# A change to a kernel

A Trainium2 kernel in raw Bass. Each change is traced through the code before it is run; then its result is given, and at the end why.

## The kernel

This version passes the check below. Parts that the changes do not touch are left out, as marked.

~~~python
import numpy as np
import concourse.bass as bass
from concourse import mybir
from contextlib import ExitStack
F32 = mybir.dt.float32
BF16 = mybir.dt.bfloat16
F32R = mybir.dt.float32r
I16 = mybir.dt.int16
ACT = mybir.ActivationFunctionType
ALU = mybir.AluOpType
AX_X = mybir.AxisListType.X
P = 128
B, T, D = 8, 100, 512
N = B * T
C = D // P
HALF = N // 2
TC = 361
S = 16
# ... lines 19 to 27 left out
PARAM_AT, _at = {}, 0
for _name, _w in PARAM_WIDTHS.items():
    PARAM_AT[_name] = _at
    _at += _w
NPARAM = _at
class Core:
# ... lines 34 to 38 left out
    def release(self):
        self.nc.clear_and_free_semaphores(self.held)
        self.nc.all_engine_barrier()
        self.held = []
def layer_norm(nc, core, tag, src, dst, eps, affine=None, fetch=None):
    QUARTER = N // 4
    with ExitStack() as ctx:
# ... lines 46 to 48 left out
        spare = ctx.enter_context(nc.sbuf_tensor(f"{tag}_spare", [P, 1], F32))
        mean_ready, cen_ready, sq_ready, var_ready, std_ready, inv_ready, scaled = (core.sem(f"{tag}_{n}") for n in (
            "mean_ready", "cen_ready", "sq_ready", "var_ready", "std_ready", "inv_ready", "scaled"))
        block = ctx.enter_context(nc.Block())
# ... lines 53 to 98 left out
class HalfNorm:
    def __init__(self, core, tag, src, dst, eps, mean_bank, var_banks, sem=None, row_sums=()):
        self.row_sums = row_sums
        self.core, self.src, self.dst, self.eps = core, src, dst, eps
# ... lines 103 to 166 left out
    def invert(self, dve, u, i):
        tok = self.tok(u, i)
        dve.wait_ge(self.std_ready, 2 * u + i + 1)
        dve.reciprocal(self.std[:, tok], self.std[:, tok]).then_inc(self.inv_ready, 1)
# ... lines 171 to 179 left out
def mixer_stage(nc, core, a, fetch):
    X = core.X
    with ExitStack() as ctx:
        def sb(name, shape, dt=F32):
            return ctx.enter_context(nc.sbuf_tensor(f"mix_{name}", shape, dt))
# ... lines 185 to 200 left out
        block = ctx.enter_context(nc.Block())
# ... lines 202 to 296 left out
        def _(act):
            act.dma_start(decay[:, :], a["mix_A"]).then_inc(sem["decay_in"], 16)
            act.dma_start(core.params[:, :], a["params"]).then_inc(sem["params_in"], 16)
# ... lines 300 to 392 left out
G = 8
TF_PIECE = 2 * C * F // (G * B)
# ... lines 395 to 398 left out
PARTS = 5
# ... lines 400 to 403 left out
CTX_SLOTS = 2
# ... lines 405 to 409 left out
def norm_quantise_stage(nc, core, a, tokens, w_raw, weights, w_vi, w_vt, early_in, ring_in, values, block):
    X, psum = core.X, core.psum
# ... lines 412 to 416 left out
    with ExitStack() as ctx:
        def sb(name, shape, dt=F32):
            return ctx.enter_context(nc.sbuf_tensor(f"nq_{name}", shape, dt))
# ... lines 420 to 424 left out
        edge = sb("edge", [P, C, B])
        w_sum, w_mean = sb("w_sum", [P, C, 6]), sb("w_mean", [P, C, 6])
        y, m = sb("y", [P, 2, C, HALF], BF16), sb("m", [P, 2, C, HALF], BF16)
        gain, shift, spare = sb("gain", [P, 4, C]), sb("shift", [P, 4, C]), sb("spare", [P, 1])
        stage = sb("stage", [P, STAGES, D])
# ... lines 430 to 437 stand in the diff
        def quarter_of(q):
            return slice(q * QUARTER, (q + 1) * QUARTER)
        def spread(t):
# ... lines 441 to 444 left out
        def _(sp):
            sp.dma_start(third[:, :, :], a["context"][2]).then_inc(ring_in[2], 16)
            for u, (b, i) in enumerate(V_UNITS):
                sp.wait_ge(S_["v_out"], u + 1)
                first = int(i == 2)
                sp.dma_start(values[b, i, first:rows_of(u)], stage[first:rows_of(u), u % STAGES, :]).then_inc(v_saved[u % STAGES], 16)
                if i == 2 and b + 3 != B:
                    sp.wait_ge(S_["edge"], b + 1)
                    if b + 3 < B:
                        sp.dma_start(slots[b % 3], a["context"][b + 3]).then_inc(ring_in[b % 3], 16)
                    else:
                        sp.dma_start(slots[b % 3], a["context"][b % 3]).then_inc(early_in["first_contexts"][b % 3], 16)
            u = len(V_UNITS)
            sp.wait_ge(S_["v_out"], u + 1)
            sp.dma_start(values[:, 2, 0, :], last_stage).then_inc(early_in["last_rows_saved"], 16)
# ... lines 460 to 462 left out
        def _(pe):
# ... lines 464 to 466 left out
            def value_unit(u):
# ... lines 468 to 471 left out
                if u >= RING:
                    pe.wait_ge(S_["v_out"], u - RING + 1)
# ... lines 474 to 478 left out
                mm.then_inc(S_["v_mm"], 1)
# ... lines 480 to 486 left out
            pe.wait_ge(S_["v_out"], u - RING + 1)
            pe.wait_ge(S_["edge"], B)
            for k in range(C):
                mm = pe.matmul(psum[0:B, 4 + u % RING, :], edge[:, k, :], w_vi[:, k, :],
                               start=(k == 0), stop=(k == C - 1))
            mm.then_inc(S_["v_mm"], 1)
        @block.scalar
# ... lines 494 to 500 stand in the diff
                                              scale=core.param("v_in", k))
                    last.then_inc(S_["w_scaled"], 1)
                    act.wait_ge(S_["w_scaled"], j + 1)
                    act.activation(weights.v3[:, 0, 0], w_raw[:, :, V_COL:V_COL + P], ACT.Copy).then_inc(S_["w_hi"], 1)
                    return
                own = slice(PART_COL[j], PART_COL[j] + P)
                for k in range(C):
                    last = act.activation(w_raw[:, k, own], w_raw[:, k, own], ACT.Identity, scale=core.param(PART_IN[j], k),
                                          bias=w_mean[:, k, PART_COL[j] // P:PART_COL[j] // P + 1])
                last.then_inc(S_["w_scaled"], 1)
                act.wait_ge(S_["w_scaled"], j + 1)
                act.activation(weights.two[:, 0, j], w_raw[:, :, own], ACT.Copy).then_inc(S_["w_hi"], 1)
# ... lines 513 to 519 stand in the diff
                for c in range(C):
                    last = act.activation(work[:, c, half_of(j % 2)], cen[:, c, half_of(h)], ACT.Identity,
                                          scale=gain[:, n, c:c + 1], bias=shift[:, n, c:c + 1])
                last.then_inc(S_["scaled"], 1)
            def values_out(u):
                act.wait_ge(S_["v_mm"], u + 1)
                if u == len(V_UNITS):
                    act.wait_ge(S_["quantised"], len(units))
                elif u >= STAGES:
                    act.wait_ge(v_saved[u % STAGES], 16 * (u // STAGES))
                act.activation(last_stage if u == len(V_UNITS) else stage[0:rows_of(u), u % STAGES, :], psum[0:rows_of(u), 4 + u % RING, :],
                               ACT.Copy).then_inc(S_["v_out"], 1)
# ... lines 532 to 550 left out
                    scale_weights(scale_weights_after[u])
                if u in scale_inputs_after:
                    scale_inputs(scale_inputs_after[u])
        @block.vector
# ... lines 555 to 562 stand in the diff
                    last = dve.scalar_tensor_tensor(w_mean[:, :, h], w_sum[:, :, h], -1.0 / P, core.params[:, at:at + C],
                                                    ALU.mult, ALU.mult)
                last.then_inc(S_["w_mean"], 1)
            def split_weights(j):
                dve.wait_ge(S_["w_hi"], j + 1)
                if j == PARTS:
                    wv = w_raw[:, :, V_COL:V_COL + P]
                    dve.tensor_tensor(wv, wv, weights.v3[:, 0, 0], ALU.subtract).then_inc(S_["v_rest"], 1)
                    dve.wait_ge(S_["v_rest"], 1)
                    dve.tensor_copy(weights.v3[:, 0, 1], wv).then_inc(S_["v_mid"], 1)
                    return
                dve.tensor_tensor(weights.two[:, 1, j], w_raw[:, :, PART_COL[j]:PART_COL[j] + P], weights.two[:, 0, j],
                                  ALU.subtract).then_inc(S_["w_lo"], 1)
            def norm_twice(h):
                dve.wait_ge(S_["all_ready"], h + 1)
                dve.reciprocal(all_inv[:, half_of(h)], all_std[:, half_of(h)]).then_inc(S_["inv_ready"], 1)
# ... lines 579 to 582 left out
            def quantise(j):
# ... lines 584 to 586 left out
                dve.wait_ge(S_["scaled"], j + 1)
                dve.tensor_scalar(y[:, r], t, FP8_MAX, -FP8_MAX, ALU.min, ALU.max).then_inc(S_["clip_done"], 1)
                dve.wait_ge(S_["clip_done"], j + 1)
                dve.tensor_scalar(m[:, r].bitcast(I16), y[:, r].bitcast(I16), EXPONENT_BITS, None,
                                  ALU.bitwise_and).then_inc(S_["exponent"], 1)
                dve.wait_ge(S_["exponent"], j + 1)
                dve.tensor_scalar(m[:, r], m[:, r], FP8_MIN_NORMAL, ROUND, ALU.max, ALU.mult).then_inc(S_["magic"], 1)
                dve.wait_ge(S_["magic"], j + 1)
                dve.tensor_tensor(t, y[:, r], m[:, r], ALU.add).then_inc(S_["summed"], 1)
                dve.wait_ge(S_["summed"], j + 1)
                dve.tensor_tensor(tokens(n)[:, :, half_of(h)], t, m[:, r], ALU.subtract).then_inc(S_["quantised"], 1)
            def residual(h):
                dve.wait_ge(S_["one_ready"], h + 1)
                dve.reciprocal(one_std[:, half_of(h)], one_std[:, half_of(h)]).then_inc(S_["one_inv"], 1)
                dve.wait_ge(S_["one_inv"], h + 1)
                dve.tensor_tensor(one_std[:, half_of(h)], one_std[:, half_of(h)], all_std[:, half_of(h)],
                                  ALU.mult).then_inc(S_["ratio"], 1)
                dve.wait_ge(S_["ratio"], h + 1)
# ... lines 605 to 608 left out
                    done, 1)
                dve.wait_ge(done, 2 * h + 1)
                dve.tensor_tensor(work[:, 0, half_of(h)], work[:, 0, half_of(h)], work[:, 1, half_of(h)], ALU.add).then_inc(
                    done, 1)
# ... lines 613 to 623 stand in the diff
                mean = psum[:, q // 2, (q % 2) * QUARTER:(q % 2 + 1) * QUARTER]
                dve.tensor_tensor(cen[:, :, quarter_of(q)], X[:, :, quarter_of(q)], spread(mean), ALU.subtract).then_inc(
                    S_["cen_ready"], 1)
            for h in range(2):
# ... lines 628 to 639 left out
        def _(pool):
            for b in range(B):
                pool.wait_ge(ring_in[b % 3], 16 * (b // 3 + 1))
                pool.tensor_copy(edge[:, :, b], slots[b % 3][:, :, TILES[2][0]]).then_inc(S_["edge"], 1)
            pool.wait_ge(S_["v_mid"], 1)
            pool.tensor_tensor(weights.v3[:, 0, 2], w_raw[:, :, V_COL:V_COL + P], weights.v3[:, 0, 1], ALU.subtract).then_inc(
                S_["v_low"], 1)
    return {"v_saved": v_saved, **{n: S_[n] for n in ("v_out", "quantised", "w_lo", "v_low")}}
def grouped_attention(nc, core, a, xqf, xqv, w_raw, weights, kv_raw, o_raw, yf, abs_sums, tern, last_rows_saved,
                      first_contexts, std_rows, quant, block):
    X, psum, ctxT, nrm, two, v3 = core.X, core.psum, core.ctx, tern.nrm, weights.two, weights.v3
    R2 = TILES[2][1]
    with ExitStack() as ctx:
        def sb(name, shape, dt=F32):
            return ctx.enter_context(nc.sbuf_tensor(f"qa_{name}", shape, dt))
# ... lines 655 to 665 left out
        w_sum, w_mean = sb("w_sum", [P, C]), sb("w_mean", [P, C])
# ... lines 667 to 679 left out
        S_ = {n: core.sem(f"qa_{n}") for n in (
            "measured",
            "w_in", "kv_in", "o_in", "sm_in", "scales",
            "w_sum", "w_mean", "w_scaled", "w_hi", "w_lo", "v_scaled", "v_hi", "v_rest", "v_mid", "v_low",
            "o_hi", "o_lo", "rsm_ready", "row_scale_in",
            "unit_mm", "raw_ready", "sq_ready", "hi_ready", "lo_ready", "var_mm", "rows_std", "inv_ready", "inv_saved", "inv_in",
            "scaled", "heads_ready", "v_mm", "v_out",
            "ctx_mm", "ctx_st", "stats_ready", "sd_ready", "recip_done",
            "rs_ready", "ctx_nrm", "tx_mm", "tx_out",
            "s_mm", "nm_ready", "exp_done", "rsum_ready", "prob_ready", "pt_mm",
            "pt_out_act", "pt_out_dve", "o_mm", "o_read", "y_clip", "y_exp", "y_magic", "y_sum",
            "catq_ready", "proj_mm", "proj_out")}
        def steps(step):
            for g in range(G):
# ... lines 694 to 698 left out
        UNITS = 2 * G * PARTS
# ... lines 700 to 717 left out
        def ends_half(n):
            return n % 4 == 3 and n + 1 < G * B
        def part_made(n, since):
            g, j = (n - since) // B, (n - since) % B
            return (g + 1, j) if n >= since and j <= PARTS and g + 1 < G else None
        @block.sync
        def _(sp):
# ... lines 725 to 728 left out
            def load(g, slot):
                if g == 0:
                    sp.dma_start(w_raw[:, :, :], a["qa_w"][1]).then_inc(S_["w_in"], 16)
                if not early(g, 1):
                    sp.wait_ge(S_["o_lo"], g * 4)
                sp.dma_start(o_raw[:, :, :], a["qa_o"][g]).then_inc(S_["o_in"], 16)
                if g + 1 < G:
                    sp.wait_ge(S_["ctx_mm"], max(1, g * B))
                    sp.dma_start(kv_raw[:, 1 - slot], a["qa_kv"][g + 1]).then_inc(S_["kv_in"], 16)
                    load_smooth(g + 1)
            def inverse_rows(m):
                sp.wait_ge(S_["inv_ready"], m + 1)
                sp.dma_start(std_rows[m], rows[:, (m % 4) * T:(m % 4 + 1) * T]).then_inc(S_["inv_saved"], 16)
                sp.wait_ge(S_["inv_saved"], 16 * m + 16)
                if m:
                    sp.wait_ge(S_["scaled"], m)
                sp.dma_start(inv[:, :, :], std_rows[m].unsqueeze(0).broadcast_to([P, PARTS, T])).then_inc(S_["inv_in"], 16)
            def step(g, s, b, n):
                if b == 0:
                    load(g, s)
                if n + 1 < G * B:
                    inverse_rows(n + 1)
                if n + 2 < G * B:
                    sp.wait_ge(S_["ctx_mm"], n + 1)
                    sp.dma_start(ctxT[:, n % 2], a["context"][(n + 2) % B]).then_inc(ctx_in[n % 2], 16)
                if b == 7 and g + 2 < G:
                    sp.wait_ge(S_["w_lo"], (g + 1) * PARTS)
                    sp.wait_ge(S_["v_low"], g + 1)
                    sp.dma_start(w_raw[:, :, :], a["qa_w"][g + 2]).then_inc(S_["w_in"], 16)
            sp.wait_ge(quant["v_low"], 1)
            sp.dma_start(row_scale[:, :], a["qa_wsc"]).then_inc(S_["row_scale_in"], 16)
            sp.dma_start(kv_raw[:, 0], a["qa_kv"][0]).then_inc(S_["kv_in"], 16)
            load_smooth(0)
            sp.wait_ge(last_rows_saved, 16)
            inverse_rows(0)
            steps(step)
            sp.wait_ge(S_["kv_in"], 16 * G)
            sp.wait_ge(S_["w_lo"], (G - 1) * PARTS)
            sp.wait_ge(S_["v_low"], G - 1)
            for j in range(tern.LEAD):
                tern.fetch(sp, a, j, tern.first[:, j, :])
        @block.tensor
        def _(pe):
            ident = core.ident
            def project_unit(u, chunks=range(C)):
                h, j = half_and_part(u)
                bank = bank_of(u)
                if chunks[0] == 0:
                    if h >= 2:
                        pe.wait_ge(S_["w_lo"], (h // 2 - 1) * PARTS + j + 1)
# ... lines 779 to 785 left out
                if chunks[-1] == C - 1:
                    mm.then_inc(S_["unit_mm"], 1)
# ... lines 788 to 798 left out
            def project_values(g, s, b, n):
                if b == 0 and g:
                    pe.wait_ge(S_["v_low"], g)
                if n:
                    pe.wait_ge(S_["v_out"], n)
# ... lines 804 to 807 left out
                mm.then_inc(S_["v_mm"], 1)
            def project_context(g, s, b, n):
# ... lines 810 to 813 left out
                if n < CTX_SLOTS:
                    pe.wait_ge(first_contexts[n], 16)
                else:
                    pe.wait_ge(ctx_in[n % 2], 16 * (n // 2))
                for i, (t0, rows) in enumerate(TILES):
                    if i == 2:
                        pe.wait_ge(S_["v_out"], n + 1)
# ... lines 821 to 824 left out
                mm.then_inc(S_["ctx_mm"], 1)
# ... lines 826 to 850 left out
            def weigh_values(b, n):
# ... lines 852 to 857 left out
                mm.then_inc(S_["o_mm"], 1)
            def project_out(g, quad, c, u, bank=4):
                if quad == 0:
                    pe.wait_ge(S_["o_lo"], g * 4 + c + 1)
                if c == 0:
                    pe.wait_ge(S_["catq_ready"], u + 4)
                if not early(u, 1) and bank == 4:
                    pe.wait_ge(S_["proj_out"], u)
# ... lines 866 to 869 left out
                mm.then_inc(S_["proj_mm"], 1)
# ... lines 871 to 922 left out
        def _(act):
# ... lines 924 to 936 left out
            def heads_out(n):
# ... lines 938 to 1037 left out
        def _(dve):
            def unit_out(u):
                h, j = half_and_part(u)
                dve.wait_ge(S_["unit_mm"], u + 1)
                if h >= 2:
                    dve.wait_ge(S_["scaled"], 4 * (h - 1))
# ... lines 1044 to 1053 left out
            def invert_rows(m):
                dve.wait_ge(S_["rows_std"], m // 4 + 1)
                own = rows[:, (m % 4) * T:(m % 4 + 1) * T]
                dve.reciprocal(own, own).then_inc(S_["inv_ready"], 1)
            def mean_of_weights(n):
# ... lines 1059 to 1066 left out
                dve.reduce_sum(w_sum[:, :], w_raw[:, :, own], AX_X).then_inc(S_["w_sum"], 1)
                dve.wait_ge(S_["w_sum"], u + 1)
                dve.scalar_tensor_tensor(w_mean[:, :], w_sum[:, :], -1.0 / P, core.params[:, at:at + C], ALU.mult,
                                         ALU.mult).then_inc(S_["w_mean"], 1)
            def low_weights(n):
# ... lines 1072 to 1075 left out
                if j == PARTS:
                    wv = w_raw[:, :, V_COL:V_COL + P]
                    dve.wait_ge(S_["v_hi"], g)
                    dve.tensor_tensor(wv, wv, v3[:, g % 2, 0], ALU.subtract).then_inc(S_["v_rest"], 1)
                    dve.wait_ge(S_["v_rest"], g)
                    dve.tensor_copy(v3[:, g % 2, 1], wv).then_inc(S_["v_mid"], 1)
                    return
                dve.wait_ge(S_["w_hi"], (g - 1) * PARTS + j + 1)
                dve.tensor_tensor(two[:, 1, j], w_raw[:, :, PART_COL[j]:PART_COL[j] + P], two[:, 0, j],
                                  ALU.subtract).then_inc(S_["w_lo"], 1)
            def split_o(g, c):
                if c == 0:
                    dve.wait_ge(S_["o_in"], g * 16 + 16)
                if not early(g, 1):
                    dve.wait_ge(S_["proj_mm"], (g - 1) * B + 5 + c)
                dve.tensor_copy(o2[:, 0, :, c * P:(c + 1) * P], o_raw[:, :, c * P:(c + 1) * P]).then_inc(S_["o_hi"], 1)
            def smooth_root(g, slot):
                dve.wait_ge(S_["sm_in"], g * 16 + 16)
                dve.reciprocal(rsm[:, slot, :], smooth[:, :]).then_inc(S_["rsm_ready"], 1)
            def values_out(b, n):
                dve.wait_ge(S_["v_mm"], n + 1)
                dve.tensor_scalar(v[:, b % 2, :], psum[0:T, 1, 256:256 + P], core.param("wv_scale")[0:T], None,
                                  ALU.mult).then_inc(S_["v_out"], 1)
            def context_stats(n):
                dve.wait_ge(S_["ctx_mm"], n + 1)
# ... lines 1101 to 1107 left out
            def normalise_keys(n):
                dve.wait_ge(S_["sd_ready"], n + 1)
                dve.reciprocal(sd[:, :], sd[:, :]).then_inc(S_["recip_done"], 1)
# ... lines 1111 to 1113 left out
            def maxima(n):
                dve.wait_ge(S_["s_mm"], n + 1)
                dve.reduce_max(nm[:, 0:2], psum[0:T, 6:8, 0:TC], AX_X, negate=True)
                dve.reduce_max(nm[:, 2:4], psum[0:T, 6:8, TC:TC + T], AX_X, negate=True).then_inc(S_["nm_ready"], 1)
            def normalise_probs(n):
                dve.wait_ge(S_["exp_done"], n + 1)
                dve.reciprocal(rsum[:, :], sums[:, :]).then_inc(S_["rsum_ready"], 1)
# ... lines 1121 to 1131 left out
            def read_out(g, s, b, n):
                if b == 0:
                    dve.wait_ge(S_["rsm_ready"], g + 1)
                dve.wait_ge(S_["o_mm"], n + 1)
                dve.tensor_tensor(yf[:, :, :], psum[:, 6, 0:4 * T].rearrange("p (j t) -> p j t", t=T),
                                  rsm[:, s, :].unsqueeze(2).broadcast_to([P, 4, T]), ALU.mult).then_inc(S_["o_read"], 1)
            def quantise(n):
                if not early(n, 1):
                    dve.wait_ge(S_["catq_ready"], n)
                dve.wait_ge(S_["o_read"], n + 1)
                dve.tensor_scalar(yb[:, :, :], yf[:, :, :], FP8_MAX, -FP8_MAX, ALU.min, ALU.max).then_inc(S_["y_clip"], 1)
# ... lines 1143 to 1148 left out
            def add_out(quad, c, u, bank=4):
                dve.wait_ge(S_["proj_mm"], u + 1)
                xs = X[:, c, quad * HALF:(quad + 1) * HALF]
                dve.scalar_tensor_tensor(xs, psum[:, bank, 0:HALF], out_scale[:, :], xs, ALU.mult, ALU.add).then_inc(
                    S_["proj_out"], 1)
            def step(g, s, b, n):
# ... lines 1155 to 1164 left out
                if n + 1 < G * B:
# ... lines 1166 to 1184 left out
                if b == B - 1 and g + 1 < G:
                    smooth_root(g + 1, 1 - s)
            dve.wait_ge(quant["v_out"], len(V_UNITS))
            for saved in quant["v_saved"]:
                dve.wait_ge(saved, 16 * (len(V_UNITS) // len(quant["v_saved"])))
# ... lines 1190 to 1203 left out
            dve.wait_ge(last_rows_saved, 16)
# ... lines 1205 to 1207 left out
            def thresholds():
                scale, half = core.scale, core.half
                dve.wait_ge(tern.all_sum, 1)
                dve.tensor_scalar(scale[:, :], psum[:, 4, 0:2], 1.0 / (D * F), 1e-8, ALU.mult, ALU.max).then_inc(
                    tern.scale_ready, 1)
                dve.wait_ge(tern.scale_ready, 1)
                for i in range(2):
                    for sign in range(2):
                        dve.tensor_scalar(half[:, 2 * i + sign:2 * i + sign + 1], scale[:, i:i + 1], 0.5 - sign, None,
                                          ALU.mult).then_inc(tern.half_ready, 1)
            steps(step)
            last = G * B - 1
# ... lines 1220 to 1224 left out
            dve.wait_ge(S_["measured"], G * B)
            dve.reduce_sum(core.total[:, :], abs_sums[:, :].rearrange("p (w n) -> p w n", w=2), AX_X).then_inc(tern.totalled, 2)
            probs_out(last)
            read_out(G - 1, 1, B - 1, last)
# ... lines 1229 to 1238 left out
        def _(pool):
            def scale_heads(n):
# ... lines 1241 to 1245 left out
                pool.tensor_tensor(heads[:, :, :], raw[:, h % 2, :, (n % 4) * T:(n % 4 + 1) * T], inv[:, :, :],
                                   ALU.mult).then_inc(S_["scaled"], 1)
# ... lines 1248 to 1255 left out
            def low_values(n):
                made = part_made(n, 2)
                if made and made[1] == PARTS:
                    g = made[0]
                    pool.wait_ge(S_["v_mid"], g)
                    pool.tensor_tensor(v3[:, g % 2, 2], w_raw[:, :, V_COL:V_COL + P], v3[:, g % 2, 1],
                                       ALU.subtract).then_inc(S_["v_low"], 1)
            def low_o(g, c):
                cols = slice(c * P, (c + 1) * P)
                pool.wait_ge(S_["o_hi"], g * 4 + c + 1)
                pool.tensor_tensor(o2[:, 1, :, cols], o_raw[:, :, cols], o2[:, 0, :, cols],
                                   ALU.subtract).then_inc(S_["o_lo"], 1)
            def round_off(b, n):
                pool.wait_ge(S_["y_magic"], n + 1)
                pool.tensor_tensor(yt[:, :, :], yb[:, :, :], ym[:, :, :], ALU.add).then_inc(S_["y_sum"], 1)
                if not early(n, B):
                    pool.wait_ge(S_["proj_mm"], n - b % 4 - 4)
                pool.wait_ge(S_["y_sum"], n + 1)
                pool.tensor_tensor(catq[b // 4][:, :, (b % 4) * T:(b % 4 + 1) * T], yt[:, :, :], ym[:, :, :],
                                   ALU.subtract).then_inc(S_["catq_ready"], 1)
# ... lines 1276 to 1282 left out
                for u in behind(n):
                    low_squares(u)
                if b >= C:
                    low_o(g, b - C)
# ... lines 1287 to 1292 stand in the diff
    c = (b + 2) % 4
    if b < 2:
        return g - 1, 0, c, n - OUT_LAG
    if b < OUT_LAG:
        return g - 1, 1, c, n - OUT_LAG
# ... lines 1298 to 1304 stand in the diff
        def sb(name, shape, dt=F32):
            return ctx.enter_context(nc.sbuf_tensor(f"tf_{name}", shape, dt))
        ring = sb("ring", [P, tern.SLOTS - tern.LEAD, 2 * D])
        w_up, w_down = sb("w_up", [P, C, F], F32R), sb("w_down", [P, FC, D], F32R)
        low_up, low_down = sb("low_up", [P, C, P], BF16), sb("low_down", [P, D], BF16)
        hid = sb("hid", [P, 2, HALF])
        h2 = sb("h2", [P, 2, 2, HALF], F32R)
        spare = sb("spare", [P, 1])
        parts = sb("parts", [P, 2, C, N], F32R)
# ... lines 1314 to 1320 stand in the diff
            return whole, whole[:, 0:D].rearrange("p (c o) -> p c o", c=C), whole[:, D:2 * D]
        def half_of(h):
            return slice(h * HALF, (h + 1) * HALF)
        def quarter(i):
            return slice(i * QUARTER, (i + 1) * QUARTER)
        def cols(j):
            return slice(j * P, (j + 1) * P)
        def last_mean_at(i):
# ... lines 1329 to 1334 stand in the diff
                    sp.wait_ge(S_["down_ready"], j - tern.SLOTS + 1)
                tern.fetch(sp, a, j, piece(j)[0])
            early.fetch(sp, a)
        @block.tensor
        def _(pe):
# ... lines 1340 to 1360 left out
            def keep_busy(count):
                for i in range(count):
                    pe.matmul(psum[:, 5, 0:HALF], core.ones[:, :], nrm.sq[:, 0, 0:HALF], start=True, stop=True)
            def mean_of_last(i):
# ... lines 1365 to 1370 stand in the diff
                hidden(at, 1)
                for j in range(FC):
                    last = down(at, j)
                    if j + 2 < FC:
# ... lines 1375 to 1382 left out
            pe.wait_ge(nrm.std_ready, 6)
# ... lines 1384 to 1391 left out
        def _(act):
            def high_parts(at, i):
                tok = nrm.tok(at, i)
                act.wait_ge(nrm.normed, 2 * at + i + 1)
                if i == 0:
                    act.activation(parts[:, 0, :, tok], X[:, :, tok], ACT.Copy)
# ... lines 1398 to 1403 stand in the diff
                for j in range(FC):
                    m, r = at * FC + j, j % 2
                    act.wait_ge(S_["h_mm"], m + 1)
                    act.activation(hid[:, r, :], psum[:, 4 + r, 0:HALF], ACT.Gelu,
# ... lines 1408 to 1427 left out
        def _(dve):
            def ternary_up(j):
                _, up, _ = piece(j)
                dve.wait_ge(tern.raw_in[j % tern.SLOTS], 16 * (j // tern.SLOTS + 1))
# ... lines 1432 to 1454 left out
            dve.wait_ge(tern.half_ready, 4)
# ... lines 1456 to 1498 left out
def gated_ffn_stage(nc, core, a, w, nrm, scratch, text_out, block):
    X, psum = core.X, core.psum
    with ExitStack() as ctx:
        def sb(name, shape, dt=F32):
            return ctx.enter_context(nc.sbuf_tensor(f"gf_{name}", shape, dt))
# ... lines 1504 to 1508 left out
        scaled = sb("scaled", [P, C, HALF])
        spare = sb("spare", [P, 1])
        S_ = {n: core.sem(f"gf_{n}") for n in (
            "zeroed", "part_hi", "part_lo", "h_mm", "gate_ready", "hid_ready", "hi_ready", "h2_ready", "y_all", "y_out",
            "sq_ready", "ssq_ready", "ssq_mm", "rms_ready", "inv_ready", "scaled_ready", "last_mean", "saved")}
# ... lines 1514 to 1521 left out
        def weights(j):
# ... lines 1523 to 1526 left out
        def _(sp):
            sp.wait_ge(text_out["proj_mm"], 2 * C)
# ... lines 1529 to 1534 left out
        def _(pe):
            def hidden(half, j):
# ... lines 1537 to 1539 left out
                for u in range(2):
# ... lines 1541 to 1547 left out
                    for part, k in by_part if first else by_row:
                        if first:
                            pe.wait_ge(S_["part_lo" if part else "part_hi"], half * C + k + 1)
                        mm = pe.matmul(hidden_bank(m, u), weights(j)[:, u, k * P:(k + 1) * P],
# ... lines 1552 to 1571 left out
            for half in range(2):
# ... lines 1573 to 1590 left out
                if half:
                    pe.wait_ge(nrm.std_ready, 6)
# ... lines 1593 to 1637 left out
        def _(dve):
# ... lines 1639 to 1642 left out
            def scale_by_rms(rows):
                for c in rows:
                    dve.tensor_tensor(scaled[:, c, :], psum[:, c, 0:HALF], rms[:, 0, :], ALU.mult).then_inc(
# ... lines 1646 to 1651 left out
            def scale_last_by_rms(i):
                tok = nrm.tok(3, i)
                dve.wait_ge(S_["rms_ready"], 2 + i + 1)
                dve.reciprocal(rms[:, 1, quarter(i)], rms[:, 1, quarter(i)]).then_inc(S_["inv_ready"], 1)
# ... lines 1656 to 1660 left out
                dve.tensor_tensor(X[:, :, tok], X[:, :, tok], scaled[:, :, quarter(i)], ALU.add).then_inc(S_["y_out"], 1)
# ... lines 1662 to 1737 left out
class LatentEarly:
    def __init__(self, nc, ctx):
        self.both = ctx.enter_context(nc.sbuf_tensor("la_w_both", [P, 2 * C * 2 * P], F32))
# ... lines 1741 to 1743 left out
        self.w_qt = ctx.enter_context(nc.sbuf_tensor("la_w_qt", [P, 4, D], F32))
        self.w_kt = ctx.enter_context(nc.sbuf_tensor("la_w_kt", [P, 4, LORA], F32))
# ... lines 1746 to 1751 left out
class TernaryEarly:
    LEAD, SLOTS = 3, 8
    def __init__(self, nc, core, w_raw):
        self.core = core
        self.first = w_raw[:, :, :].rearrange("p c o -> p (c o)").rearrange("p (s x) -> p s x", s=self.LEAD)
        self.nrm = HalfNorm(core, "tf_ln", core.X, core.X, 1e-5, (5, 7, 6, None), ((7, 7), (6, 6), (7, 7), (5, 6)),
                            nc.alloc_semaphore, [("mean", 2), ("var", 2)])
        (self.totalled, self.all_sum, self.scale_ready, self.half_ready) = self.sems = tuple(
            nc.alloc_semaphore(f"tf_{n}") for n in ("totalled", "all_sum", "scale_ready", "half_ready"))
# ... lines 1761 to 1776 left out
def latent_attention_stage(nc, core, a, Y, nrm, early, last, scratch, stored, block):
# ... lines 1778 to 1785 left out
    X, psum = core.X, core.psum
# ... lines 1787 to 1799 left out
    with ExitStack() as ctx:
        def sb(name, shape, dt=F32):
            return ctx.enter_context(nc.sbuf_tensor(f"la_{name}", shape, dt))
# ... lines 1803 to 1820 left out
        S_ = {n: core.sem(f"la_{n}") for n in (
            "tables_in", "values_in", "join_mm", "join_out", "lat_t", "lat_s_out", "lat_mm", "lat_out", "krot_parts", "krot_ready",
            "unit_mm", "act", "dve", "turned", "qrot_ready", "s_mm", "masked", "nm_ready", "exp_done", "rsum_ready",
            "prob_ready", "pt_mm", "pt_out", "o_mm", "o_out", "proj_mm", "proj_out", "copied",
            "gw_ready", "mag_ready", "sign_ready", "sum_mm", "scale_ready", "big_ready", "big_scale", "what_ready",
            "diff_ready", "made_ready")}
        S_.update(wa_in=early.wa_in, wrot_in=early.wrot_in, keys_in=early.keys_in)
# ... lines 1828 to 2220 left out
def image_text_projections(nc, core, a, Y, qn, kT, v, rms, values, early, last, scratch, stored, w_q, ctxT, made, latent,
                           block):
    X, psum = core.X, core.psum
    EPS = 1e-5
    groups = GROUPS
    with ExitStack() as ctx:
        def sb(name, shape, dt=F32):
            return ctx.enter_context(nc.sbuf_tensor(f"itp_{name}", shape, dt))
# ... lines 2229 to 2232 left out
        S_ = {n: core.sem(f"itp_{n}") for n in (
            "ln_summed", "mean_ready", "cen_ready", "ln_sq_ready", "sq_added", "var_ready", "std_ready", "ln_inv_ready", "ln_normed", "q_scaled",
            "w_q", "w_kt", "sq_ready", "inv_ready", "last_diff", "last_made")}
# ... lines 2236 to 2437 left out
def image_text_attention(nc, core, a, qn, kT, v, last_rms, oT, early, nrm, w_q, ring, made, block):
    X, psum = core.X, core.psum
# ... lines 2440 to 2443 left out
    with ExitStack() as ctx:
        def sb(name, shape, dt=F32):
            return ctx.enter_context(nc.sbuf_tensor(f"it_{name}", shape, dt))
        spare = sb("spare", [P, 1])
        vb = sb("vb", [P, C])
        nm, ratio = sb("nm", [T, 2, 4]), sb("ratio", [T, 2, 2])
# ... lines 2450 to 2456 left out
        o_raw = early.both[:, 0:C * T].rearrange("p (c t) -> p c t", c=C)
        S_ = {n: core.sem(f"it_{n}") for n in (
            "wo_in", "vb_ready", "s_mm", "nm_ready", "exp_done", "inv_ready", "ratio_ready", "text_ready", "turned",
            "pt_mm", "pt_out", "o_mm",
            "last_inv", "last_keys", "o_act", "rs_ready", "wide_ready", "r_out", "scaled", "o_out", "proj_mm", "proj_out")}
# ... lines 2462 to 2470 left out
        def _(pe):
# ... lines 2472 to 2487 left out
            def weigh(b, p):
# ... lines 2489 to 2498 left out
                if p == PAIRS - 1:
                    mm.then_inc(S_["o_mm"], 1)
# ... lines 2501 to 2525 left out
            def project(i):
                c, h = i % C, i // C
                if 2 <= i < C:
                    pe.wait_ge(S_["proj_out"], i - 1)
# ... lines 2530 to 2532 left out
                mm.then_inc(S_["proj_mm"], 1)
# ... lines 2534 to 2542 left out
            pe.wait_ge(S_["proj_out"], C)
# ... lines 2544 to 2549 left out
        def _(act):
            def result_out(b):
                act.wait_ge(S_["o_mm"], b + 1)
                if b:
                    act.wait_ge(S_["scaled"], b)
                act.activation(o_raw, psum[:, 6, 0:4 * T].rearrange("p (c t) -> p c t", t=T), ACT.Copy).then_inc(S_["o_act"], 1)
# ... lines 2556 to 2577 left out
        def _(dve):
# ... lines 2579 to 2583 left out
            def maxima(n):
# ... lines 2585 to 2590 left out
                dve.reduce_max(nm[:, r, 0:2], psum[0:T, 2 * r:2 * r + 2, 0:IMG], AX_X, negate=True)
                dve.reduce_max(nm[:, r, 2:4], psum[0:T, 2 * r:2 * r + 2, IMG:TC], AX_X, negate=True).then_inc(S_["nm_ready"], 1)
            def ratios(n):
# ... lines 2594 to 2597 left out
                dve.reciprocal(ratio[:, p % 2, :], sums[:, b % 2, 1, 2 * p:2 * p + 2]).then_inc(S_["inv_ready"], 1)
                dve.wait_ge(S_["inv_ready"], n + 1)
                dve.tensor_tensor(ratio[:, p % 2, :], ratio[:, p % 2, :], sums[:, b % 2, 0, 2 * p:2 * p + 2],
                                  ALU.mult).then_inc(S_["ratio_ready"], 1)
            def roots(b):
# ... lines 2603 to 2605 left out
                dve.reciprocal(rs[:, :], sums[:, b % 2, 0]).then_inc(S_["rs_ready"], 1)
# ... lines 2607 to 2620 left out
            v_b, v_img_b = (core.params[:, PARAM_AT[x]:PARAM_AT[x] + C] for x in ("v_b", "v_img_b"))
# ... lines 2622 to 2625 left out
            dve.reciprocal(last_rms, last_rms).then_inc(S_["last_inv"], 1)
# ... lines 2627 to 2639 left out
            def add_out(i):
                c, h = i % C, i // C
                dve.wait_ge(S_["proj_mm"], i + 1)
                xs = X[:, c, h * HALF:(h + 1) * HALF]
                dve.scalar_tensor_tensor(xs, project_bank(i), core.param("o_b", c), xs, ALU.add,
                                         ALU.add).then_inc(S_["proj_out"], 1)
            for i in range(C):
                add_out(i)
            dve.wait_ge(S_["proj_out"], C)
# ... lines 2649 to 2659 left out
        def _(pool):
            def scale_text(n):
# ... lines 2662 to 2664 left out
                pool.tensor_tensor(text, text, ratio[:, r, :].unsqueeze(2).broadcast_to([T, 2, TC - IMG]),
# ... lines 2666 to 2672 left out
            def finish(b):
                pool.wait_ge(S_["r_out"], b + 1)
                pool.wait_ge(S_["o_act"], b + 1)
                pool.tensor_tensor(r_all[:, :, :], o_raw, r_all[:, :, :], ALU.mult).then_inc(S_["scaled"], 1)
                pool.wait_ge(S_["scaled"], b + 1)
# ... lines 2678 to 2688 left out
    return {n: S_[n] for n in ("proj_mm", "proj_out")}
def build(nc, a):
    with ExitStack() as ctx:
        core = Core(nc)
        core.psum = ctx.enter_context(nc.psum_tensor("psum", [P, 8, 512], F32))
        core.bank = [core.psum[:, i, :] for i in range(8)]
        def sb(name, shape, dt=F32):
            return ctx.enter_context(nc.sbuf_tensor(name, shape, dt))
        core.X = sb("X", [P, C, N])
        core.room, core.norm_std = sb("room", [P, 2, C, N]), sb("norm_std", [P, N])
        core.room_at = lambda at, width: core.room[:, :, :, :].rearrange("p i c t -> p (i c t)")[:, at:at + width]
        core.keep = sb("keep", [P, 4 * HALF], F32R)
        core.params = sb("params", [P, NPARAM])
        core.ident, core.avg = sb("ident", [P, P]), sb("avg", [P, P])
        core.ones = sb("ones", [P, P])
        core.same64 = sb("same64", [P, P], BF16)
        consts = sb("consts", [P, 6])
        core.eps = {1e-5: consts[:, 0:1], 1e-6: consts[:, 1:2], 1.0: consts[:, 2:3],
                    float(np.finfo(np.float32).eps): consts[:, 3:4], -1.0: consts[:, 4:5], 1e-5 * 1e-5: consts[:, 5:6]}
        core.param = lambda name, c=0: core.params[:, PARAM_AT[name] + c:PARAM_AT[name] + c + 1]
        scratch = nc.dram_tensor("gf_ternary", (QUADS, 4, P, 3 * D), F32, kind="Internal").ap()
        values = nc.dram_tensor("it_values", (B, 3, P, D), F32, kind="Internal").ap()
        std_rows = nc.dram_tensor("qa_std_rows", (G * B, PARTS, T), F32, kind="Internal").ap()
        abs_sums = sb("tf_abs_sums", [P, G * B])
        core.total, core.scale, core.half = sb("tf_total", [P, 2]), sb("tf_scale", [P, 2]), sb("tf_half", [P, 4])
        middle = ctx.enter_context(ExitStack())
        early = LatentEarly(nc, middle)
# ... lines 2716 to 2721 stand in the diff
            o_raw = early.w_qt
            yf = early.w_kt[:, :, :].rearrange("p h l -> p (h l)")[:, 0:4 * T].rearrange("p (j t) -> p j t", t=T)
            w_vi = early.both[:, 0:2 * C * 256].rearrange("p (c o) -> p c o", c=C)
            early_in = {n: nc.alloc_semaphore(f"early_{n}_in") for n in ("values", "weights")}
            early_in["last_rows_saved"] = nc.alloc_semaphore("nq_last_rows_saved")
            early_in["first_contexts"] = [nc.alloc_semaphore(f"qa_first_context{r}") for r in range(CTX_SLOTS)]
            ring_in = [nc.alloc_semaphore(f"nq_context_in{r}") for r in range(CTX_SLOTS + 1)]
            def fetch_early(sp):
                sp.dma_start(w_vi, a["it_vi"]).then_inc(early_in["values"], 16)
                sp.dma_start(o_raw[:, :, :], a["it_vt"]).then_inc(early_in["values"], 16)
                sp.dma_start(w_raw[:, :, :], a["qa_w"][0]).then_inc(early_in["weights"], 16)
# ... lines 2733 to 2735 left out
            core.release()
            xqf = front.enter_context(nc.sbuf_tensor("qa_xqf", [P, 3, C, N], F32R))
            xqv = core.room_at(2 * PARTS * HALF, C * N // 2).bitcast(BF16).rearrange("p (c t) -> p c t", c=C)
# ... lines 2739 to 2755 stand in the diff
        stored = nc.alloc_semaphore("gf_stored")
        Y = core.room[:, 0]
        last = LastGated(nc, core, rest)
        block = ctx.enter_context(nc.Block())
        latent = latent_attention_stage(nc, core, a, Y, tern.nrm, early, last, scratch, stored, block)
        core.held += [stored, last.stored, last.image_keys_in, last.context_in]
        nrm = HalfNorm(core, "gf_ln", core.X, core.X, 1e-5, (6, 7, 7, 4), ((7, 7), (7, 7), (7, 7), (5, 6)),
                       nc.alloc_semaphore, [("mean", 0), ("var", 0), ("mean", 1), ("var", 1), ("mean", 2), ("var", 2)])
        text_out = image_text_stage(nc, core, a, Y, values, early, nrm, last, scratch, stored, latent, block)
        middle.close()
        core.held += nrm.sems
        w = ctx.enter_context(nc.sbuf_tensor("gf_w", [P, FC - 1, 3, D], F32R))
        gated_ffn_stage(nc, core, a, w, nrm, scratch, text_out, block)
    core.release()
# ... lines 2770 to 2798 left out
def ternary_pieces(*weights):
    return np.concatenate([w.reshape(-1, P, TF_PIECE) for w in weights])
# ... lines 2801 to 2803 left out
def lay_out(i):
# ... lines 2805 to 2826 left out
    return dict(
        x=k_major(x.T), params=np.ascontiguousarray(np.concatenate(packed, axis=1)),
# ... lines 2829 to 2848 left out
def kernel(**inputs):
# ... lines 2850 to 2853 left out
    aps = {n: nc.dram_tensor(f"in_{n}", v.shape, mybir.dt.from_np(v.dtype), kind="ExternalInput").ap()
           for n, v in arrays.items()}
    aps["out"] = nc.dram_tensor("out", (P, C, N), F32, kind="ExternalOutput").ap()
# ... lines 2857 to 2860 left out
~~~

## The check

Each version is built for the chip and then run in the instruction-level simulator with its race detector on. The run must end, and the outputs must be finite and agree with the reference within bounds. A version can fail by a data race, a semaphore race, a deadlock, NaN or inf, wrong values, a read of memory that it has not written, or a refusal by the build. The simulator fills memory that was never written with NaN and refuses most reads of bytes that still belong to an earlier tile.

## Change 1, to the kernel above

~~~diff
--- before.py
+++ after.py
@@ -430,8 +430,8 @@
         last_stage = core.norm_std[0:B, 0:D]
         S_ = {n: core.sem(f"nq_{n}") for n in (
             "x_added", "mean_ready", "cen_ready", "sq_ready", "sq_added", "var_ready", "all_ready", "one_ready", "inv_ready", "lno_ready",
-            "one_inv", "ratio", "in_recip", "gains", "scaled", "clip_done", "exponent", "magic", "summed", "quantised",
-            "w_sum", "w_mean", "w_scaled", "w_hi", "w_lo", "v_rest", "v_mid", "v_low", "edge", "v_mm", "v_out")}
+            "one_inv", "ratio", "gains", "scaled", "clip_done", "exponent", "magic", "summed", "quantised",
+            "w_mean", "w_scaled", "w_hi", "w_lo", "v_rest", "v_mid", "v_low", "edge", "v_mm", "v_out")}
         v_saved = [core.sem(f"nq_v_saved{r}") for r in range(STAGES)]
         def half_of(h):
             return slice(h * HALF, (h + 1) * HALF)
@@ -494,7 +494,7 @@
         def _(act):
             def scale_weights(j):
                 if j == 0:
-                    act.wait_ge(S_["w_mean"], 1)
+                    act.wait_ge(S_["w_mean"], 2)
                 if j == PARTS:
                     for k in range(C):
                         last = act.activation(w_raw[:, k, V_COL:V_COL + P], w_raw[:, k, V_COL:V_COL + P], ACT.Copy,
@@ -513,7 +513,7 @@
             def scale_inputs(j):
                 h, n = units[j]
                 if j == 0:
-                    act.wait_ge(S_["gains"], 2)
+                    act.wait_ge(S_["gains"], 6)
                 act.wait_ge(S_["lno_ready"], 2 * h + 2)
                 if j >= 2:
                     act.wait_ge(S_["quantised"], j - 1)
@@ -555,8 +555,8 @@
         def _(dve):
             def mean_of_weights():
                 dve.wait_ge(early_in["weights"], 16)
-                dve.reduce_sum(w_sum[:, :, :], w_raw[:, :, :].rearrange("p c (h o) -> p c h o", o=P), AX_X).then_inc(S_["w_sum"], 1)
-                dve.wait_ge(S_["w_sum"], 1)
+                dve.reduce_sum(w_sum[:, :, :], w_raw[:, :, :].rearrange("p c (h o) -> p c h o", o=P), AX_X).then_inc(S_["w_mean"], 1)
+                dve.wait_ge(S_["w_mean"], 1)
                 for j in range(PARTS):
                     h = PART_COL[j] // P
                     at = PARAM_AT[PART_IN[j]]
@@ -613,11 +613,11 @@
             for h in range(2):
                 add_rows(h, X, S_["x_added"])
             for n, kind in enumerate(KINDS):
-                dve.reciprocal(gain[:, n, :], core.params[:, PARAM_AT[kind]:PARAM_AT[kind] + C]).then_inc(S_["in_recip"], 1)
-            dve.wait_ge(S_["in_recip"], 4)
+                dve.reciprocal(gain[:, n, :], core.params[:, PARAM_AT[kind]:PARAM_AT[kind] + C]).then_inc(S_["gains"], 1)
+            dve.wait_ge(S_["gains"], 4)
             ln_w, ln_b = (core.params[:, PARAM_AT[x]:PARAM_AT[x] + C].unsqueeze(1).broadcast_to([P, 4, C]) for x in ("ln_w", "ln_b"))
             dve.tensor_tensor(shift[:, :, :], gain[:, :, :], ln_b, ALU.mult).then_inc(S_["gains"], 1)
-            dve.wait_ge(S_["gains"], 1)
+            dve.wait_ge(S_["gains"], 5)
             dve.tensor_tensor(gain[:, :, :], gain[:, :, :], ln_w, ALU.mult).then_inc(S_["gains"], 1)
             for q in range(4):
                 dve.wait_ge(S_["mean_ready"], q // 2 + 1)
@@ -1287,6 +1287,7 @@
             steps(step)
             round_off(B - 2, G * B - 2)
             round_off(B - 1, G * B - 1)
+    return {n: S_[n] for n in ("ctx_mm", "unit_mm", "proj_mm", "proj_out", "o_mm", "catq_ready", "measured")}
 OUT_LAG = 6
 LAST_BANKS = (0, 1, 2, 3)
 def out_chunk(g, b, n):
@@ -1298,7 +1299,7 @@
     return g, 0, c, n - OUT_LAG
 def before(g, s, b, n, lag):
     return (g, s, b - lag, n - lag) if b >= lag else (g - 1, 1 - s, b - lag + B, n - lag)
-def ternary_ffn_stage(nc, core, a, tern, early):
+def ternary_ffn_stage(nc, core, a, tern, early, heads_out, block):
     X, psum = core.X, core.psum
     LEAD, nrm, half = 2, tern.nrm, core.half
     with ExitStack() as ctx:
@@ -1314,7 +1315,6 @@
         S_ = {n: core.sem(f"tf_{n}") for n in (
             "part_hi", "part_lo", "last_mean", "up_low", "down_low", "up_ready", "down_ready", "h_mm", "hid_ready", "hi_ready", "h2_ready", "y_all", "y_out")}
         core.held += [*tern.sems, *tern.raw_in]
-        block = ctx.enter_context(nc.Block())
         def piece(j):
             r = j % tern.SLOTS
             whole = tern.first[:, r, :] if r < tern.LEAD else ring[:, r - tern.LEAD, :]
@@ -1329,6 +1329,7 @@
             return psum[:, (4, 7)[i], quarter(i)]
         @block.sync
         def _(sp):
+            sp.wait_ge(heads_out["ctx_mm"], G * B)
             for j in range(tern.LEAD, FC):
                 if j >= tern.SLOTS:
                     sp.wait_ge(S_["up_ready"], j - tern.SLOTS + 1)
@@ -1365,6 +1366,7 @@
                 for c in range(C):
                     mm = pe.matmul(last_mean_at(i), core.avg[:, :], X[:, c, nrm.tok(3, i)], start=(c == 0), stop=(c == C - 1))
                 mm.then_inc(S_["last_mean"], 1)
+            pe.wait_ge(heads_out["proj_out"], 2 * C * G)
             nrm.mean(pe, 1)
             for at in range(2):
                 hidden(at, 0)
@@ -1398,6 +1400,7 @@
                     return
                 for c in range(C):
                     act.activation(parts[:, 0, c, tok], X[:, c, tok], ACT.Copy).then_inc(S_["part_hi"], 1)
+            act.wait_ge(heads_out["proj_mm"], 2 * C * G)
             high_parts(0, 0)
             high_parts(0, 1)
             for at in range(2):
@@ -2716,6 +2719,7 @@
         lead = middle.enter_context(ExitStack())
         w_raw = lead.enter_context(nc.sbuf_tensor("qa_w_raw", [P, C, GW], F32))
         tern = TernaryEarly(nc, core, w_raw)
+        both = ctx.enter_context(ExitStack())
         with ExitStack() as front:
             core.ctx = front.enter_context(nc.sbuf_tensor("context", [P, CTX_SLOTS, C, TC], F32))
             kv_raw = early.both[:, 0:2 * C * 256].rearrange("p (s c o) -> p s c o", s=2, c=C)
@@ -2739,17 +2743,17 @@
             weights = GroupWeights(nc, front)
             def tokens(n):
                 return xqv if n == KINDS.index("v_in") else xqf[:, (0, 1, None, 2)[n]]
-            block = front.enter_context(nc.Block())
+            block = both.enter_context(nc.Block())
             quant = norm_quantise_stage(nc, core, a, tokens, w_raw, weights, w_vi, o_raw, early_in, ring_in, values, block)
             last_rows_saved, first_contexts = early_in.pop("last_rows_saved"), early_in.pop("first_contexts")
             core.held += early_in.values()
             core.held += ring_in
             core.held.append(last_rows_saved)
             core.held += first_contexts
-            grouped_attention(nc, core, a, xqf, xqv, w_raw, weights, kv_raw, o_raw, yf, abs_sums, tern, last_rows_saved,
-                              first_contexts, std_rows, quant, block)
-        core.release()
-        ternary_ffn_stage(nc, core, a, tern, early)
+            heads_out = grouped_attention(nc, core, a, xqf, xqv, w_raw, weights, kv_raw, o_raw, yf, abs_sums, tern,
+                                          last_rows_saved, first_contexts, std_rows, quant, block)
+        ternary_ffn_stage(nc, core, a, tern, early, heads_out, block)
+        both.close()
         core.release()
         lead.close()
         rest = middle.enter_context(ExitStack())
~~~

### Trace

**Step 1. The diff in order.**
- `S_` of the norm stage: `in_recip` and `w_sum` go, and their increments move onto `gains` and `w_mean`.
- ACT waits: `w_mean` 1 becomes 2, `gains` 2 becomes 6.
- DVE: the reduce and four reciprocals increment the shared names, and waits become 1, 4 and 5.
- `grouped_attention` returns seven semaphores.
- `ternary_ffn_stage` takes `heads_out` and `block` and loses its own Block.
- New waits: SP `ctx_mm` 64, PE `proj_out` 64, ACT `proj_mm` 64 (2*C*G = 2*4*8).
- `build`: the Block moves to `both`. The barrier and release between attention and FFN go, so `front`'s bytes are reused inside one block.

**Step 2. Merged counters.** `w_mean`: the reduce raises it to 1, DVE waits for 1, and the last of the five scaled means raises it to 2. ACT waits for 2, so it cannot pass on the reduce alone. VectorE's read after write still has its semaphore, which the Trainium skill (VectorE) demands. `gains`: four reciprocals give 4, DVE waits 4, shift gives 5, DVE waits 5, gain gives 6, ACT waits 6. The gain write is in place after shift has read it, ordered by the wait for 5. Increments come from one engine with a wait between phases, so no wait can be met by a wrong increment. These hunks close.

**Step 3. Semaphore total.** Nothing is released between the stages now. The norm stage has 29 names plus `v_saved`, attention 60 plus `ctx_in` and `piece_in`, the FFN 13, and `tern` 4 plus eight `raw_in` plus HalfNorm's. That is roughly 140 to 150 with the early ones, against 256 in the core. The amount reserved by the builder is not printed, but the room looks sufficient.

**Step 4. SP's first new writes.** `for j in range(tern.LEAD, FC)` starts with j = 3 to 7 into `ring` slots 0 to 4, with no slot wait. `ring` is 5*1024*4 = 20480 bytes. If the stack allocator reuses the place of `front`, it lies on `context` (2*4*361*4 = 11552 bytes) and the first 8928 bytes of `qa_xqf`.

Could PE still be reading `context`? `mm.then_inc(S_["ctx_mm"], 1)` occurs per n, so 64 means that n = 63 has been read. The context loads finished too: slots 0 and 1 each get 31 loads, and PE waits 16*31 for n = 62 and 63 before its matmuls.

Could PE still be reading `xqf`? SP's `inverse_rows(63)`, issued at step 62, waits `inv_ready` 64. DVE's `invert_rows(63)` waits `rows_std` 16, which needs the last half's projections. So every unit matmul is behind SP already. This closes without needing the hidden step order.

**Step 5. `early.fetch(sp, a)`.** It writes `early.both`, `w_qt` and `w_kt`, which attention uses as `kv_raw`, `o_raw` and `yf`. The pool's `low_o(7, 3)` runs at step 63, and DVE quantises the last `yf` after that. Is `ctx_mm` 64 enough? Not alone. But the loop tests `j >= tern.SLOTS` and waits on `up_ready` and `down_ready`. F is not printed; that branch implies FC above 8. DVE's ternary work stands behind its own attention stream, whose adds wait on `proj_mm` 64. PE issued those after `o_lo` 32 and `catq_ready` 64. So `o_raw` and `yf` are past use when the last slot waits open.

**Step 6. ACT.** The first instruction after its definitions waits `proj_mm` 64, then `high_parts(0, 0)` waits `nrm.normed` 1. `parts` may lie on attention's small tensors, `out_scale` among them, which DVE's last adds read after `proj_mm`. Does the normed wait order those reads? `normed` for the first half could in principle come before the quad 1 adds, if DVE interleaves so; the tail (lines 1229 to 1238) is left out. `parts` starts near byte 97700 if F is 2048, and where `out_scale` lies is not printed. This stays open but small.

**Step 7. DVE writes of `w_up`, `w_down`.** They follow `dve.wait_ge(tern.half_ready, 4)` and the whole attention stream on DVE. The final adds need the last projections, which need the pool's last `catq_ready`, which needs the last softmax and values. So PE, ACT and pool reads of the attention tensors are behind them. Other DVE and ACT lines of the FFN are left out.

**Step 8. PE and PSUM.** `pe.wait_ge(heads_out["proj_out"], 2 * C * G)`: each `add_out` gives 1, two quads by four chunks by eight groups is 64, so the count is reachable and all of X is updated. Banks 0 to 3 and 4 are read out. Then `nrm.mean(pe, 1)` writes bank 7, as `mean_bank` is (5, 7, 6, None).

The variance of unit 0 also uses bank 7, as `var_banks[0]` is (7, 7). Since `high_parts(0, 0)` is the first ACT work of the FFN, ACT's square root of that variance stands in attention's tail. The removed barrier used to order that read before the write. What orders it now? `proj_out` 64 does if DVE's `invert(0, i)`, which waits `std_ready` 2*u+i+1, precedes the last add. Otherwise it could be a wait inside `HalfNorm.mean`. Both places (lines 103 to 166 and 1229 to 1238) are left out. By the Trainium skill (PSUM), a TensorE write and a ScalarE read in one bank collide, so this is the point with least cover. Nothing printed shows the order to be missing.

**Step 9. Block and stack.** The norm and attention stages already shared one block while the first's tensors were freed, so a third stage in it is the same form. `both.close()` precedes `core.release()`, so clears still come after the block's end. `lead.close()` follows, after `w_raw`'s last use as `tern.first`. Deadlock: the three new waits ask for totals of 64 that attention, earlier in each queue, produces. None depends on FFN work.

**Step 10. Weighing.** No certain fault appears in printed lines. The riskiest new access is the `ring` DMA over `context` and `xqf`, closed by `sp.wait_ge(heads_out["ctx_mm"], G * B)` together with `inverse_rows(63)`. The remaining risk is a data race on bank 7 or on a small attention tensor, resting on unseen lines. The forecast is a pass, with a race as the alternative.

Verdict before the run: it passes the check (chance of passing: 62 in 100).

### Result

The version failed with a data race.

~~~text
PsumBankConflict: PSUM bank conflict (core 0): PE WRITE(psum) and the earlier Activation READ(psum) both use PSUM bank 7, partitions 0-31, and nothing orders them: the earlier instruction is Activation instruction #1573 and engine PE is only synchronized with Activation instructions through #1572.
Prior Instruction I-9126 : ACT Activation wait:S[tf_ln_var_ready]>=2 out=[dt.float32@norm_std_set+200:[[800, 128], [1, 200]]] in=[dt.float32@psum_set+3784:[[4096, 128], [1, 200]], dt.float32@consts_set:[[6, 128], [1, 1]], 1, 0] func=ActivationFunctionType.Sqrt  update:S[tf_ln_std_ready]++1
Current Instruction I-13422 :  PE Matmult wait:S[qa_proj_out]>=64 out=[dt.float32@psum_set+3584:[[4096, 128], [1, 400]]] in=[dt.float32@X_set+400:[[3200, 128], [1, 400]], dt.float32@avg_set:[[128, 128], [1, 128]]] start_tensor_calc=True stop_tensor_calc=False tile_size=(128, 128) tile_position=(0, 0) 
~~~

## Trying a fix

Step 8 already found this fault. The PE write waiting `qa_proj_out` 64 is `nrm.mean(pe, 1)` in bank 7 (3584 = 7 * 512). The earlier ACT `Sqrt` reads 3784, half 0's second variance, and raises `tf_ln_std_ready`. PE needs that semaphore's count of 2.

~~~diff
--- before.py
+++ after.py
@@ -1368,4 +1368,5 @@
                 mm.then_inc(S_["last_mean"], 1)
             pe.wait_ge(heads_out["proj_out"], 2 * C * G)
+            pe.wait_ge(nrm.std_ready, 2)
             nrm.mean(pe, 1)
             for at in range(2):
~~~

ACT raises `std_ready` once per quarter, so 2 means that both square roots of half 0 have left bank 7. They need only `var_ready` 2, raised by matmuls that PE likely issued in attention's tail, so a deadlock is unlikely. Later increments come after the counted ones on the same engine. The check stopped at the first conflict, so another lost order, such as `parts` over `out_scale` from step 6, may still show. That is the main risk against a pass. Chance of passing: 77 in 100.

The patched version passed the check.

The passing run confirms the forecast that the added wait closes the bank 7 conflict, and no second fault showed; the patched version was not run on a chip. The wait cures the fault and keeps the shared block. It gives up only PE's freedom to start unit 1's mean before both square roots of unit 0. "likely issued in attention's tail" is a guess at left-out lines. The run reported no race on `parts`.

## Why change 1 failed

In the kernel before the change, `core.release()` with its `all_engine_barrier()` stood between the stages, so every ACT read of attention's tail came before the FFN's first matmul.

The deciding rule is the Trainium skill's (PSUM): a TensorE write and a ScalarE read of one bank and quadrant need a semaphore order. The wait on `proj_out` counts only DVE's adds and did not carry ACT's second square root of half 0 with it.

A chip is exposed too: overlap raises PSUM_COLLISION and wrong read data, and an early write would overwrite the variance. How often that timing occurs was not run.

The trace in hindsight. Step 8 reached the exact pair and called it "the point with least cover", but let it pass with "Nothing printed shows the order to be missing". Step 10 then named the `ring` DMA as the riskiest new access, against step 8's own finding, and kept bank 7 only as a remaining risk. Step 8 had assumed that either `HalfNorm.mean` or an `invert` before the last add could supply the order.

Printed code spoke against the first: both FFN stages call `pe.wait_ge(nrm.std_ready, 6)` themselves, so at least that wait of PE on square roots is written at the caller. With the barrier gone, the only new PE wait was on a DVE count that says nothing by itself of ACT. That made a race the better forecast, though DVE's tail is not printed.

Step 5 says the branch on `tern.SLOTS` implies FC above 8; a branch that might never run implies nothing.

Step 6 left a possible race between `parts` and `out_scale` open. The patched version does not touch those lines, and its passing run reported no race there. The counts of 60, 29 and 13 names, 31 context loads per slot and 8928 bytes hold.

To carry over. When a barrier between two stages is replaced by semaphore waits, list for each PSUM bank and quadrant the next stage's first access by each engine and the last earlier access by every other engine, and require semaphore waits, direct or by way of a third engine, that order the two; a count raised by DVE does not by itself cover an ACT read.
